# A change to a kernel

A Trainium2 kernel in raw Bass. Each change is traced through the code before it is run; then its result is given, and at the end why.

## The inputs

The reference program's inputs, by name, type and shape:

~~~text
x: float32 [16, 256, 128]
ctx_1024: float32 [16, 1601, 128]
L0_attn_Wq: float32 [128, 128]
L0_attn_bq: float32 [128]
L0_attn_Wk: float32 [128, 128]
L0_attn_bk: float32 [128]
L0_attn_Wv: float32 [128, 128]
L0_attn_bv: float32 [128]
L0_attn_Wo: float32 [128, 128]
L0_attn_bo: float32 [128]
L0_xattn_prefix_k: float32 [10, 128]
L0_xattn_prefix_v: float32 [10, 128]
L0_ffn_wg: float32 [64, 128]
L0_ffn_shared_w1: float32 [768, 128]
L0_ffn_shared_w2: float32 [128, 384]
L0_ffn_expert_w1: float32 [64, 768, 128]
L0_ffn_expert_w2: float32 [64, 128, 384]
~~~

## The kernel

This version passes the check below.

~~~python
from contextlib import ExitStack
import numpy as np
import concourse.bass as bass
from concourse import mybir
F32 = mybir.dt.float32
BF16 = mybir.dt.bfloat16
I32 = mybir.dt.int32
ALU = mybir.AluOpType
ACT = mybir.ActivationFunctionType
AX = mybir.AxisListType
P = 128
BATCHES, SEQ, DIM = 16, 256, 128
TOKENS = BATCHES * SEQ
TILES = TOKENS // P
CTX, PREFIX = 1601, 10
KEYS = CTX + PREFIX
KCH = -(-KEYS // P)
KLAST = KEYS - (KCH - 1) * P
CLAST = CTX - (KCH - 1) * P
EXPERTS, TOPK, CAP, FFN = 64, 8, 160, 384
FCH = FFN // P
SLOTS = EXPERTS * CAP
HALF = CAP // 2
SPARE = CAP
ZROWS = 76
ROW = DIM + EXPERTS + 1
EPS = 1e-5
GROUP = 4
STEP = 4
BANK = 512
FAR = 1.0e6
EW = 2 * FFN + FCH * DIM
C_ID, C_COS, C_SIN, C_MASK = 0, 128, 384, 640
C_TRI, C_BASE, C_END = 1024, 1152, 1216
def constants():
    c = np.zeros((P, C_END), np.float32)
    c[:, C_ID:C_ID + P] = np.eye(P)
    inv = (1.0 / np.float32(10000.0) ** (np.arange(0, DIM, 2, dtype=np.float32) / np.float32(DIM))).astype(np.float32)
    ang = np.repeat(np.arange(SEQ, dtype=np.float32)[:, None] * inv[None, :], 2, axis=-1)
    sign = np.where(np.arange(DIM) % 2 == 0, -1.0, 1.0).astype(np.float32)
    c[:, C_COS:C_COS + SEQ] = np.cos(ang).T
    c[:, C_SIN:C_SIN + SEQ] = np.sin(ang).T * sign[:, None]
    q = np.arange(P)[:, None]
    far = np.float32(-1e30)
    c[:, C_MASK:C_MASK + P] = np.where(np.arange(P)[None] <= q, 0, far)
    c[:, C_MASK + 2 * P:C_MASK + 3 * P] = c[:, C_MASK:C_MASK + P]
    c[:, C_TRI:C_TRI + P] = np.arange(P)[:, None] < np.arange(P)[None]
    c[:, C_BASE:C_BASE + EXPERTS] = np.arange(EXPERTS) * CAP + 1
    return c
def wait(eng, sem, value):
    if isinstance(value, int) and value <= 0:
        return
    eng.wait_ge(sem, value)
def wait_apart(eng, met, sem, value):
    if isinstance(value, int):
        return wait(eng, sem, value)
    value = eng.to_reg(value)
    eng.wait_ge(met, 1)
    eng.wait_ge(sem, value)
class Chain:
    def __init__(self, eng, sem, item, per):
        self.eng, self.sem, self.base, self.per, self.n = eng, sem, item * per, per, 0
    def __call__(self, instruction, met=None):
        instruction.then_inc(self.sem, 1)
        self.n += 1
        if met is not None:
            wait_apart(self.eng, met, self.sem, self.base + self.n)
        else:
            self.eng.wait_ge(self.sem, self.base + self.n)
    def end(self):
        assert self.n == self.per, (self.n, self.per)
def decoder_layer(nc, x, ctxT, ctxN, preT, preV, wqkvo, bcol, bo, wgT, sw, ew, cst, out):
    slots = nc.dram_tensor("slots", [SLOTS, ROW], F32, kind="Internal").ap()
    acc1 = nc.dram_tensor("acc1", [TOKENS + SPARE, DIM], F32, kind="Internal").ap()
    es = ExitStack()
    with es:
        def sb(name, shape, dt=F32):
            return es.enter_context(nc.sbuf_tensor(name, shape, dt))
        def sem(name):
            return es.enter_context(nc.semaphore(name))
        X = sb("X", [P, TILES, DIM])
        x3T = sb("x3T", [P, TOKENS])
        C = sb("C", [P, C_END])
        ident = C[:, C_ID:C_ID + P]
        W = sb("W", [P, 6, DIM])
        bias = sb("bias", [P, 5])
        bo_all = sb("bo_all", [P, DIM])
        WG = sb("WG", [P, EXPERTS])
        SW = sb("SW", [P, EW])
        mhalf = sb("mhalf", [P, 2])
        tri = sb("tri", [P, P], BF16)
        ones = sb("ones", [P, P], BF16)
        st1 = sb("st1", [P, 2 * GROUP, 6])
        mv1 = sb("mv1", [P, 2 * GROUP, 2])
        rs1 = sb("rs1", [P, 2 * GROUP])
        vv1 = sb("vv1", [P, 2 * GROUP])
        xn = sb("xn", [P, 2 * GROUP, DIM])
        xnT = sb("xnT", [P, GROUP, SEQ])
        rc = sb("rc", [P, 2, 2 * SEQ])
        rsn = sb("rsn", [P, 2, 2 * SEQ])
        qk = sb("qk", [P, GROUP, 2 * SEQ])
        v1 = sb("v1", [P, GROUP, SEQ])
        pr = sb("pr", [P, GROUP, 3 * P])
        nm1 = sb("nm1", [P, GROUP, 2])
        sm1 = sb("sm1", [P, GROUP, 2])
        ri1 = sb("ri1", [P, GROUP, 2])
        prT = sb("prT", [P, GROUP, 3 * P])
        oT = sb("oT", [P, GROUP, SEQ])
        KT = sb("KT", [P, 2, KEYS])
        V = sb("V", [P, 2, KCH, DIM])
        st2 = sb("st2", [P, 2, 6])
        mv2 = sb("mv2", [P, 2, 2])
        vv2 = sb("vv2", [P, 2, 2])
        rs2 = sb("rs2", [P, 2, 2])
        q2n = sb("q2n", [P, 2, DIM])
        q2T = sb("q2T", [P, 2, P])
        mx = sb("mx", [P, 2, 2])
        nmx = sb("nmx", [P, 2])
        pe2 = sb("pe2", [P, 2, KEYS])
        sm2 = sb("sm2", [P, 2])
        ri2 = sb("ri2", [P, 2])
        pT = sb("pT", [P, 2, KCH * P])
        st3 = sb("st3", [P, 2, 6])
        mv3 = sb("mv3", [P, 2, 2])
        rows = sb("rows", [P, STEP, ROW])
        x3s = sb("x3s", [P, 2, P])
        nlm = sb("nlm", [P, 2])
        gt = sb("gt", [P, 2, EXPERTS])
        gsum = sb("gsum", [P, 2])
        gri = sb("gri", [P, 2])
        top = sb("top", [P, 2, TOPK])
        left = sb("left", [P, 2, EXPERTS])
        tsum = sb("tsum", [P, 2])
        mask = sb("mask", [P, 2, EXPERTS], BF16)
        before = sb("before", [P, 2, EXPERTS], BF16)
        over = sb("over", [P, EXPERTS])
        slot = sb("slot", [P, EXPERTS])
        slot8 = sb("slot8", [P, TOPK])
        idx = sb("idx", [P, STEP, TOPK], I32)
        blank = sb("blank", [HALF, 2, ROW])
        pe2f = pe2[:, :, :].rearrange("p a b -> p (a b)")
        pTf = pT[:, :, :].rearrange("p a b -> p (a b)")
        sil3 = pe2f[:, 0:FCH * BANK].rearrange("p (j c) -> p j c", j=FCH)
        o3 = pe2f[:, FCH * BANK:FCH * BANK + 2 * BANK].rearrange("p (a n c) -> p a n c", a=2, n=4)
        g3 = pTf[:, 0:2 * FCH * BANK].rearrange("p (a j c) -> p a j c", a=2, j=FCH)
        EWT = sb("EWT", [P, STEP, EW])
        er = sb("er", [HALF, STEP, 2, ROW])
        xeT = sb("xeT", [P, 2, CAP])
        sil4 = sb("sil4", [P, 2, FCH * CAP])
        g4 = sb("g4", [P, 2, FCH * CAP])
        yT = sb("yT", [P, 2, CAP])
        yr = sb("yr", [HALF, STEP, 2, DIM])
        ps = es.enter_context(nc.psum_tensor("ps", [P, 8, BANK], F32))
        s_const = sem("s_const")
        s_kvfix = sem("s_kvfix")
        s_blank = sem("s_blank")
        s_fill = sem("s_fill")
        s_ready = sem("s_ready")
        s_poolc = sem("s_poolc")
        a_x = sem("a_x")
        a_stats = sem("a_stats")
        a_rstd = sem("a_rstd")
        a_xn = sem("a_xn")
        a_xnTp = sem("a_xnTp")
        a_xnT = sem("a_xnT")
        a_qkv = sem("a_qkv")
        a_rope = sem("a_rope")
        a_qk = sem("a_qk")
        a_v = sem("a_v")
        a_sc = sem("a_sc")
        a_max = sem("a_max")
        a_exp = sem("a_exp")
        a_prob = sem("a_prob")
        a_prTp = sem("a_prTp")
        a_prT = sem("a_prT")
        a_oTp = sem("a_oTp")
        a_oT = sem("a_oT")
        a_outp = sem("a_outp")
        a_x1 = sem("a_x1")
        a_c1, a_c2, a_c3 = sem("a_c1"), sem("a_c2"), sem("a_c3")
        k_in = [sem("k_in0"), sem("k_in1")]
        v_in = [sem("v_in0"), sem("v_in1")]
        b_var = sem("b_var")
        b_rs = sem("b_rs")
        b_q2n = sem("b_q2n")
        b_q2Tp = sem("b_q2Tp")
        b_q2T = sem("b_q2T")
        b_sc = sem("b_sc")
        b_max = sem("b_max")
        b_exp = sem("b_exp")
        b_pTp = sem("b_pTp")
        b_pTa = sem("b_pTa")
        b_pTb = sem("b_pTb")
        b_pTd = sem("b_pTd")
        b_pv = sem("b_pv")
        b_x2 = sem("b_x2")
        b_x3n = sem("b_x3n")
        b_x3Tp = sem("b_x3Tp")
        b_x3T = sem("b_x3T")
        b_lg = sem("b_lg")
        b_lmax = sem("b_lmax")
        b_lexp = sem("b_lexp")
        b_mask = sem("b_mask")
        b_rank = sem("b_rank")
        b_rkd = sem("b_rkd")
        b_idx = sem("b_idx")
        b_scat = [sem(f"b_scat{i}") for i in range(STEP)]
        c_ln2, c_x2, c_rt, c_sl, c_mx = (sem(n) for n in ("c_ln2", "c_x2", "c_rt", "c_sl", "c_mx"))
        d_gate = sem("d_gate")
        d_up = sem("d_up")
        d_sil = sem("d_sil")
        d_g = sem("d_g")
        d_y = sem("d_y")
        d_o = sem("d_o")
        d_st = [sem("d_st0"), sem("d_st1")]
        w_in = [sem(f"w_in{i}") for i in range(STEP)]
        r_in = [sem(f"r_in{i}") for i in range(STEP)]
        e_xTp = sem("e_xTp")
        e_xT = sem("e_xT")
        e_h = sem("e_h")
        e_sil = sem("e_sil")
        e_g = sem("e_g")
        e_yTp = sem("e_yTp")
        e_yT = sem("e_yT")
        e_yp = sem("e_yp")
        e_y = sem("e_y")
        e_add = [sem("e_add0"), sem("e_add1")]
        f_add = sem("f_add")
        block = es.enter_context(nc.Block())
        @block.sync
        def _(sp):
            half = TILES // 2
            xt = x.rearrange("(n p) c -> p n c", p=P)
            sp.dma_start(X[:, 0:8, :], xt[:, 0:8, :]).then_inc(s_const, 16)
            sp.dma_start(C[:, :], cst).then_inc(s_const, 16)
            sp.dma_start(W[:, :, :], wqkvo).then_inc(s_const, 16)
            sp.dma_start(bias[:, :], bcol).then_inc(s_const, 16)
            sp.dma_start(bo_all[:, :], bo.to_broadcast([P, DIM])).then_inc(s_const, 16)
            sp.dma_start(X[:, 8:TILES, :], xt[:, 8:TILES, :]).then_inc(s_const, 16)
            sp.dma_start(WG[:, :], wgT).then_inc(s_const, 16)
            sp.dma_start(SW[:, :], sw).then_inc(s_const, 16)
            for p in range(2):
                sp.dma_start(KT[:, p, CTX:KEYS], preT).then_inc(s_kvfix, 16)
                sp.dma_start(V[CLAST:KLAST, p, KCH - 1, :], preV).then_inc(s_kvfix, 16)
            def load_ctx(b, p, after):
                if after:
                    sp.wait_ge(b_sc, 4 * (b - 1))
                sp.dma_start(KT[:, p, 0:CTX], ctxT[b]).then_inc(k_in[p], 16)
                if after:
                    sp.wait_ge(b_pv, 2 * (b - 1))
                whole = (KCH - 1) * P
                src = ctxN[b]
                sp.dma_start(V[:, p, 0:KCH - 1, :], src[0:whole, :].rearrange("(n p) c -> p n c", p=P))\
                    .then_inc(v_in[p], 16)
                sp.dma_start(V[0:CLAST, p, KCH - 1, :], src[whole:CTX, :]).then_inc(v_in[p], 16)
            load_ctx(0, 0, False)
            load_ctx(1, 1, False)
            sp.wait_ge(s_blank, 1)
            for h in range(2):
                sp.dma_start(slots.rearrange("(n h p) c -> h p n c", h=2, p=HALF)[h],
                             blank[:, h, :].unsqueeze(1).to_broadcast([HALF, EXPERTS, ROW])).then_inc(s_fill, 16)
            rest = (TOKENS + SPARE) // ZROWS
            sp.dma_start(acc1.rearrange("(n p) c -> p n c", p=ZROWS),
                         blank[0:ZROWS, 0, 0:DIM].unsqueeze(1).to_broadcast([ZROWS, rest, DIM])).then_inc(s_fill, 16)
            sp.dma_start(out[TOKENS:TOKENS + SPARE, :].rearrange("(h p) c -> p h c", h=2), blank[:, :, 0:DIM])\
                .then_inc(s_fill, 16)
            with sp.Fori(1, BATCHES // 2) as k:
                for p in range(2):
                    load_ctx(2 * k + p, p, True)
            def load_expert(e, i, after):
                if after:
                    sp.wait_ge(e_yTp, e - STEP + 1)
                sp.dma_start(EWT[:, i, :], ew[e]).then_inc(w_in[i], 16)
            def load_rows(e, i):
                sp.dma_start(er[:, i, :, :], slots[bass.ds(e * CAP, CAP), :].rearrange("(h p) c -> p h c", h=2))\
                    .then_inc(r_in[i], 16)
            for i in range(STEP):
                load_expert(i, i, False)
            ov = out[0:TOKENS, :].rearrange("(n p) c -> p n c", p=P)
            with sp.Fori(0, TOKENS // BANK // 2) as k:
                for p in range(2):
                    sp.wait_ge(d_o, 2 * k + p + 1)
                    sp.dma_start(ov[:, bass.ds(8 * k + 4 * p, 4), :], o3[:, p, :, :]).then_inc(d_st[p], 16)
            for i in range(STEP):
                sp.wait_ge(b_scat[i], 16 * TOPK * TILES // STEP)
            for i in range(STEP):
                load_rows(i, i)
            with sp.Fori(1, EXPERTS // STEP) as k:
                for i in range(STEP):
                    load_expert(k * STEP + i, i, True)
                    sp.wait_ge(e_add[i % 2], 32 * (2 * (k - 1) + i // 2 + 1))
                    load_rows(k * STEP + i, i)
        @block.gpsimd
        def _(pool):
            last_slot, last_row = pool.to_reg(SLOTS - 1), pool.to_reg(TOKENS + SPARE - 1)
            pool.memset(ones[:, :], 1.0)
            pool.memset(mhalf[:, :], -0.5)
            pool.memset(vv2[:, :, :], 1.0)
            pool.memset(before[:, :, :], 0.0).then_inc(s_poolc, 1)
            pool.memset(blank[:, :, :], 0.0).then_inc(s_poolc, 1)
            pool.wait_ge(s_poolc, 2)
            pool.iota(blank[:, :, ROW - 1:ROW].bitcast(I32), pattern=[[HALF, 2], [0, 1]], base=TOKENS,
                      channel_multiplier=1).then_inc(s_blank, 1)
            for i in range(STEP):
                pool.iota(rows[:, i, ROW - 1:ROW].bitcast(I32), pattern=[[0, 1]], base=P * (i - STEP),
                          channel_multiplier=1).then_inc(s_poolc, 1)
            pool.wait_ge(s_const, 8 * 16)
            with pool.Fori(0, BATCHES // GROUP) as g:
                for j in range(GROUP):
                    b = g * GROUP + j
                    pool.wait_ge(a_stats, b + 1)
                    pool.tensor_tensor(rs1[:, 2 * j:2 * j + 2], vv1[:, 2 * j:2 * j + 2], mhalf[:, :], ALU.pow)\
                        .then_inc(a_rstd, 1)
                for j in range(GROUP):
                    b = g * GROUP + j
                    pool.wait_ge(a_xn, b + 1)
                    xb = X[:, bass.ds(2 * b, 2), :]
                    pool.tensor_tensor(xb, xb, bo_all[:, :].unsqueeze(1).to_broadcast([P, 2, DIM]), ALU.add)\
                        .then_inc(a_x, 1)
                    pool.wait_ge(a_rope, b + 1)
                    pool.tensor_tensor(qk[:, j, :], rc[:, j % 2, :], rsn[:, j % 2, :], ALU.add).then_inc(a_qk, 1)
            def rstd(t, p):
                pool.wait_ge(b_var, t + 2)
                pool.tensor_tensor(rs2[:, p, :], vv2[:, p, :], mhalf[:, :], ALU.pow).then_inc(b_rs, 1)
            def scatter(t, r, ks):
                wait_apart(pool, s_blank, b_idx, t + 1)
                for k in ks:
                    pool.indirect_dma_start(slots, bass.IndirectOffsetOnAxis(ap=idx[:, r, k:k + 1], axis=0),
                                            rows[:, r, :], None, bounds_check=last_slot, oob_is_err=False)\
                        .then_inc(b_scat[r], 16)
            def period(t, r, k, lo, hi):
                if lo <= 2:
                    rstd(t, r % 2)
                if lo <= 4 <= hi:
                    scatter(t - 4, r, range(TOPK))
            pool.wait_ge(s_fill, 64)
            periods(pool, period)
            def add(e, i, k):
                if not (isinstance(e, int) and e < 2):
                    pool.wait_ge(e_add[i % 2], 32 * (2 * k + i // 2))
                wait_apart(pool, s_blank, e_y, e + 1)
                for h in range(2):
                    acc = out if i % 2 == 0 else acc1
                    pool.indirect_dma_start(
                        acc, bass.IndirectOffsetOnAxis(ap=er[:, i, h, ROW - 1:ROW].bitcast(I32), axis=0),
                        yr[:, i, h, :], None, bounds_check=last_row, oob_is_err=True,
                        compute_op=ALU.add).then_inc(e_add[i % 2], 16)
            for p in range(2):
                pool.wait_ge(d_st[p], 16 * (TOKENS // BANK // 2))
            for i in range(STEP):
                add(i, i, 0)
            with pool.Fori(1, EXPERTS // STEP) as k:
                for i in range(STEP):
                    add(k * STEP + i, i, k)
            for p in range(2):
                pool.wait_ge(e_add[p], 32 * (EXPERTS // 2))
            pool.dma_start(out[0:TOKENS, :].rearrange("(p r) c -> p (r c)", p=P),
                           acc1[0:TOKENS, :].rearrange("(p r) c -> p (r c)", p=P),
                           accum_op=ALU.add, max_dma_last_dim=4096).then_inc(f_add, 16)
            pool.wait_ge(f_add, 16)
        @block.tensor
        def _(pe):
            pe.wait_ge(s_const, 8 * 16)
            mm, tr = pe.matmul, pe.transpose
            with pe.Fori(0, BATCHES // GROUP) as g:
                for j in range(GROUP):
                    b = g * GROUP + j
                    pe.wait_ge(a_xn, b + 1)
                    if j < 2:
                        pe.wait_ge(a_x1, b - j)
                    else:
                        pe.wait_ge(a_xnT, b - 1)
                    tr(ps[:, j % 2, 0:P], xn[:, 2 * j, :], ident)
                    tr(ps[:, j % 2, P:2 * P], xn[:, 2 * j + 1, :], ident).then_inc(a_xnTp, 1)
                for j in range(GROUP):
                    b = g * GROUP + j
                    pe.wait_ge(a_xnT, b + 1)
                    if j >= 2:
                        pe.wait_ge(a_rope, b - 1)
                        pe.wait_ge(a_v, b - 1)
                    for w, (bank, col) in enumerate([(2, 0), (4, 0), (2, SEQ), (4, SEQ)]):
                        mm(ps[:, bank + j % 2, col:col + SEQ], W[:, w, :], xnT[:, j, :], start=True, stop=True)
                    for i in range(2):
                        last = mm(ps[:, 6 + j % 2, i * P:(i + 1) * P], xnT[:, j, i * P:(i + 1) * P], W[:, 4, :],
                                  start=True, stop=True)
                    last.then_inc(a_qkv, 1)
                for j in range(GROUP):
                    b = g * GROUP + j
                    pe.wait_ge(a_qk, b + 1)
                    if j == 0:
                        pe.wait_ge(a_rope, b + GROUP)
                    if j >= 2:
                        pe.wait_ge(a_max, b - 1)
                    mm(ps[:, 2 + j % 2, 0:P], qk[:, j, 0:P], qk[:, j, SEQ:SEQ + P], start=True, stop=True)
                    mm(ps[:, 2 + j % 2, P:3 * P], qk[:, j, P:2 * P], qk[:, j, SEQ:2 * SEQ], start=True,
                       stop=True).then_inc(a_sc, 1)
                for j in range(GROUP):
                    b = g * GROUP + j
                    pe.wait_ge(a_prob, b + 1)
                    if j >= 2:
                        pe.wait_ge(a_prT, b - 1)
                    for i in range(3):
                        last = tr(ps[:, 4 + j % 2, i * P:(i + 1) * P], pr[:, j, i * P:(i + 1) * P], ident)
                    last.then_inc(a_prTp, 1)
                for j in range(GROUP):
                    b = g * GROUP + j
                    pe.wait_ge(a_prT, b + 1)
                    if j == 0:
                        pe.wait_ge(a_v, b + GROUP)
                    if j >= 2:
                        pe.wait_ge(a_oT, b - 1)
                    o = ps[:, 6 + j % 2, :]
                    mm(o[:, 0:SEQ], v1[:, j, 0:P], prT[:, j, 0:SEQ], start=True, stop=False)
                    mm(o[:, P:SEQ], v1[:, j, P:SEQ], prT[:, j, SEQ:3 * P], start=False, stop=True).then_inc(a_oTp, 1)
                for j in range(GROUP):
                    b = g * GROUP + j
                    pe.wait_ge(a_oT, b + 1)
                    if j >= 2:
                        pe.wait_ge(a_x1, b - 1)
                    for i in range(2):
                        last = mm(ps[:, j % 2, i * P:(i + 1) * P], oT[:, j, i * P:(i + 1) * P], W[:, 5, :],
                                  start=True, stop=True)
                    last.then_inc(a_outp, 1)
            def period(t, r, k, lo, hi):
                p = r % 2
                o = 1 - p
                batch = (r // 2) % 2
                if lo <= 0 <= hi:
                    wait(pe, b_q2T, t + 1)
                    wait(pe, b_exp, t)
                    if p == 0:
                        pe.wait_ge(k_in[batch], 16 * (k + 1))
                    for i in range(4):
                        c0, c1 = i * BANK, min(KEYS, (i + 1) * BANK)
                        last = mm(ps[:, i, 0:c1 - c0], q2T[:, p, :], KT[:, batch, c0:c1], start=True, stop=True)
                        if i % 2:
                            last.then_inc(b_sc, 1)
                if lo <= 3 <= hi:
                    wait(pe, b_mask, t - 2)
                    wait(pe, b_lexp, t - 2)
                    mm(ps[:, 7, 0:EXPERTS], tri[:, :], mask[:, o, :], start=True, stop=False)
                    mm(ps[:, 7, 0:EXPERTS], ones[:, :], before[:, o, :], start=False, stop=True).then_inc(b_rank, 1)
                def transposed(gr):
                    wait(pe, b_exp, t)
                    if gr == 1:
                        wait(pe, b_pTd, 2 * (t - 1))
                    if gr == 2:
                        wait(pe, b_pTa, t)
                    if gr == 3:
                        wait(pe, b_pTb, t)
                    for n in range(4 * gr, min(KCH, 4 * gr + 4)):
                        w = P if n < KCH - 1 else KLAST
                        last = tr(ps[0:w, 4 + gr % 2, (n % 4) * P:(n % 4 + 1) * P], pe2[:, o, n * P:n * P + w], ident)
                    last.then_inc(b_pTp, 1)
                def values(n0, n1):
                    for n in range(n0, n1):
                        w = P if n < KCH - 1 else KLAST
                        last = mm(ps[:, 6, 0:DIM], pT[0:w, o, n * P:(n + 1) * P], V[0:w, vb, n, :],
                                  start=(n == 0), stop=(n == KCH - 1))
                    return last
                vb = (((r + STEP - 1) % STEP) // 2) % 2
                if lo <= 1 <= hi:
                    transposed(0)
                    transposed(1)
                if lo <= 2 <= hi:
                    wait(pe, b_x3n, t - 1)
                    wait(pe, b_rkd, t - 2)
                    tr(ps[:, 7, 0:P], rows[:, (r + 2) % STEP, 0:DIM], ident).then_inc(b_x3Tp, 1)
                if lo <= 1 <= hi:
                    transposed(2)
                    transposed(3)
                    wait(pe, b_x2, t - 1)
                    if o == 0:
                        pe.wait_ge(v_in[vb], 32 * (k + 1))
                    wait(pe, b_pTa, t)
                    wait(pe, b_pTb, t)
                    values(0, 8)
                if lo <= -1 <= hi:
                    wait(pe, b_q2n, t + 2)
                    if lo <= 1 <= hi:
                        wait(pe, b_pTd, 2 * t - 1)
                    tr(ps[:, 4, 0:P], q2n[:, o, :], ident).then_inc(b_q2Tp, 1)
                if lo <= 2 <= hi:
                    wait(pe, b_x3T, t - 1)
                    mm(ps[:, 7, 0:EXPERTS], x3s[:, p, :], WG[:, :], start=True, stop=True).then_inc(b_lg, 1)
                if lo <= 1 <= hi:
                    wait(pe, b_pTd, 2 * t)
                    values(8, KCH).then_inc(b_pv, 1)
            pe.wait_ge(a_x1, BATCHES)
            pe.wait_ge(s_kvfix, 64)
            pe.wait_ge(s_ready, 1)
            pe.wait_ge(s_poolc, 2)
            periods(pe, period)
            def up3(c, p):
                for j in range(FCH):
                    if not (isinstance(c, int) and c == 0):
                        pe.wait_ge(d_g, 3 * c - FCH + j + 1)
                    for bank, f, s in ((3 + j, FFN + j * P, d_gate), (j, j * P, d_up)):
                        mm(ps[:, bank, :], SW[:, f:f + P], x3T[:, bass.ds(c * BANK, BANK)],
                           start=True, stop=True).then_inc(s, 1)
            def down3(c, p):
                pe.wait_ge(d_g, 3 * c + 3)
                if not (isinstance(c, int) and c < 2):
                    pe.wait_ge(d_o, c - 1)
                for i in range(4):
                    for j in range(FCH):
                        last = mm(ps[:, 6 + p, i * P:(i + 1) * P], g3[:, p, j, i * P:(i + 1) * P],
                                  SW[:, 2 * FFN + j * DIM:2 * FFN + (j + 1) * DIM],
                                  start=(j == 0), stop=(j == FCH - 1))
                last.then_inc(d_y, 1)
            pe.wait_ge(b_x3T, TILES)
            pe.wait_ge(b_lexp, TILES)
            pe.wait_ge(b_rkd, TILES)
            up3(0, 0)
            up3(1, 1)
            down3(0, 0)
            with pe.Fori(1, TOKENS // BANK // 2) as k:
                for p in range(2):
                    up3(2 * k + p, p)
                    down3(2 * k + p - 1, 1 - p)
            down3(TOKENS // BANK - 1, 1)
            def step(e, i, k, lo, hi):
                p = i % 2
                if lo <= 0 <= hi:
                    pe.wait_ge(e_xT, e + 1)
                    pe.wait_ge(w_in[i], 16 * (k + 1))
                    if not (isinstance(e, int) and e < 2):
                        pe.wait_ge(e_g, e - 1)
                    for f0, bank in ((FFN, 3), (0, 1)):
                        for j in range(FCH):
                            last = mm(ps[:, bank + p, j * CAP:(j + 1) * CAP], EWT[:, i, f0 + j * P:f0 + (j + 1) * P],
                                      xeT[:, p, :], start=True, stop=True)
                        last.then_inc(e_h, 1)
                if lo <= 1 <= hi:
                    pe.wait_ge(e_g, e)
                    if not (isinstance(e, int) and e < 2):
                        pe.wait_ge(e_yT, e - 1)
                    w = EWT[:, (i - 1) % STEP, 2 * FFN:]
                    for j in range(FCH):
                        last = mm(ps[:, 5, 0:CAP], w[:, j * DIM:(j + 1) * DIM], g4[:, 1 - p, j * CAP:(j + 1) * CAP],
                                  start=(j == 0), stop=(j == FCH - 1))
                    last.then_inc(e_yTp, 1)
                if lo <= 2 <= hi:
                    pe.wait_ge(e_yT, e - 1)
                    if not (isinstance(e, int) and e < 3):
                        pe.wait_ge(e_y, e - 2)
                    for h in range(2):
                        last = tr(ps[0:HALF, 6, h * P:(h + 1) * P], yT[:, p, h * HALF:(h + 1) * HALF], ident)
                    last.then_inc(e_yp, 1)
                if lo <= -1 <= hi:
                    i1 = (i + 1) % STEP
                    pe.wait_ge(r_in[i1], 16 * (k + 1 + (i + 1) // STEP))
                    if not (isinstance(e, int) and e < 0):
                        pe.wait_ge(e_xT, e + 1)
                    for h in range(2):
                        last = tr(ps[:, 0, h * HALF:(h + 1) * HALF], er[:, i1, h, 0:DIM], ident[0:HALF, 0:HALF])
                    last.then_inc(e_xTp, 1)
            pe.wait_ge(d_o, TOKENS // BANK)
            steps(pe, step)
        @block.scalar
        def _(act):
            act.wait_ge(s_const, 8 * 16)
            with act.Fori(0, BATCHES // GROUP) as g:
                for j in range(GROUP):
                    b = g * GROUP + j
                    act.wait_ge(a_xnTp, b + 1)
                    act.activation(xnT[:, j, :], ps[:, j % 2, 0:SEQ], ACT.Copy).then_inc(a_xnT, 1)
                for j in range(GROUP):
                    b = g * GROUP + j
                    act.wait_ge(a_qkv, b + 1)
                    act.activation(v1[:, j, :], ps[:, 6 + j % 2, 0:SEQ], ACT.Copy).then_inc(a_v, 1)
                for j in range(GROUP):
                    b = g * GROUP + j
                    act.wait_ge(a_max, b + 1)
                    for i, (c0, c1) in enumerate(((0, P), (P, 3 * P))):
                        last = act.activation(pr[:, j, c0:c1], pr[:, j, c0:c1], ACT.Exp, bias=nm1[:, j, i:i + 1],
                                              accum_out=sm1[:, j, i:i + 1])
                    last.then_inc(a_exp, 1)
                for j in range(GROUP):
                    b = g * GROUP + j
                    act.wait_ge(a_prTp, b + 1)
                    act.activation(prT[:, j, :], ps[:, 4 + j % 2, 0:3 * P], ACT.Copy).then_inc(a_prT, 1)
                for j in range(GROUP):
                    b = g * GROUP + j
                    act.wait_ge(a_oTp, b + 1)
                    act.activation(oT[:, j, :], ps[:, 6 + j % 2, 0:SEQ], ACT.Identity, bias=bias[:, 4:5])\
                        .then_inc(a_oT, 1)
            def period(t, r, k, lo, hi):
                p, o = r % 2, 1 - r % 2
                if lo <= 1 <= hi:
                    for gr, s in ((0, b_pTa), (1, b_pTb)):
                        wait(act, b_pTp, 4 * (t - 1) + gr + 1)
                        wait(act, b_pv, t - 2)
                        act.activation(pT[:, o, gr * BANK:(gr + 1) * BANK], ps[:, 4 + gr, :], ACT.Copy).then_inc(s, 1)
                if lo <= 2 <= hi:
                    wait(act, b_x3Tp, t - 1)
                    act.activation(x3s[:, p, :], ps[:, 7, 0:P], ACT.Copy)
                    act.activation(x3T[:, bass.ds((t - 2) * P, P)], ps[:, 7, 0:P], ACT.Copy).then_inc(b_x3T, 1)
                if lo <= 0 <= hi:
                    wait(act, b_max, t + 1)
                    wait(act, b_pTp, 4 * (t - 1))
                    act.activation(pe2[:, p, :], ps[:, 0:4, :].rearrange("p a b -> p (a b)")[:, 0:KEYS], ACT.Exp,
                                   bias=nmx[:, p:p + 1], accum_out=sm2[:, p:p + 1]).then_inc(b_exp, 1)
                if lo <= -1 <= hi:
                    wait(act, b_q2Tp, t + 2)
                    act.activation(q2T[:, o, :], ps[:, 4, 0:P], ACT.Copy).then_inc(b_q2T, 1)
                if lo <= 2 <= hi:
                    wait(act, b_lmax, t - 1)
                    act.activation(gt[:, p, :], ps[:, 7, 0:EXPERTS], ACT.Exp, bias=nlm[:, p:p + 1],
                                   accum_out=gsum[:, p:p + 1]).then_inc(b_lexp, 1)
            periods(act, period)
            def silu3(c):
                for j in range(FCH):
                    act.wait_ge(d_gate, 3 * c + j + 1)
                    if not (isinstance(c, int) and c == 0):
                        act.wait_ge(d_g, 3 * c - FCH + j + 1)
                    act.activation(sil3[:, j, :], ps[:, 3 + j, :], ACT.Silu).then_inc(d_sil, 1)
            silu3(0)
            with act.Fori(1, TOKENS // BANK) as c:
                silu3(c)
            def step(e, i, k, lo, hi):
                p = i % 2
                if lo <= 0 <= hi:
                    act.wait_ge(e_h, 2 * e + 1)
                    act.activation(sil4[:, p, :], ps[:, 3 + p, 0:FCH * CAP], ACT.Silu).then_inc(e_sil, 1)
                if lo <= 1 <= hi:
                    act.wait_ge(e_yTp, e)
                    if not (isinstance(e, int) and e < 3):
                        act.wait_ge(e_yp, e - 2)
                    act.activation(yT[:, 1 - p, :], ps[:, 5, 0:CAP], ACT.Copy).then_inc(e_yT, 1)
                if lo <= -1 <= hi:
                    act.wait_ge(e_xTp, e + 2)
                    act.activation(xeT[:, 1 - p, :], ps[:, 0, 0:CAP], ACT.Copy).then_inc(e_xT, 1)
            steps(act, step)
        @block.vector
        def _(dve):
            def tile_of(t):
                return X[:, bass.ds(t, 1), :].rearrange("p a c -> p (a c)")
            dve.wait_ge(s_const, 8 * 16)
            dve.tensor_copy(tri[:, :], C[:, C_TRI:C_TRI + P]).then_inc(s_ready, 1)
            dve.wait_ge(s_poolc, 2 + STEP)
            with dve.Fori(0, BATCHES // GROUP) as g:
                for j in range(GROUP):
                    b = g * GROUP + j
                    ch = Chain(dve, a_c1, b, 2)
                    for i in range(2):
                        last = dve.bn_stats(st1[:, 2 * j + i, :], tile_of(2 * b + i))
                    ch(last, s_ready)
                    for i in range(2):
                        last = dve.bn_aggr(mv1[:, 2 * j + i, :], st1[:, 2 * j + i, :])
                    ch(last)
                    ch.end()
                    dve.tensor_scalar(vv1[:, 2 * j:2 * j + 2], mv1[:, 2 * j:2 * j + 2, 1], EPS, None, ALU.add)\
                        .then_inc(a_stats, 1)
                for j in range(GROUP):
                    b = g * GROUP + j
                    dve.wait_ge(a_rstd, b + 1)
                    for i in range(2):
                        n = 2 * j + i
                        last = dve.tensor_scalar(xn[:, n, :], tile_of(2 * b + i),
                                                 mv1[:, n, 0:1], rs1[:, n:n + 1], ALU.subtract, ALU.mult)
                    last.then_inc(a_xn, 1)
                for j in range(GROUP):
                    b = g * GROUP + j
                    dve.wait_ge(a_qkv, b + 1)
                    if j >= 2:
                        dve.wait_ge(a_qk, b - 1)
                    for w in range(2):
                        cols = slice(w * SEQ, (w + 1) * SEQ)
                        dve.scalar_tensor_tensor(rc[:, j % 2, cols], ps[:, 2 + j % 2, cols], bias[:, 2 * w:2 * w + 1],
                                                 C[:, C_COS:C_COS + SEQ], ALU.add, ALU.mult)
                        last = dve.scalar_tensor_tensor(rsn[:, j % 2, cols], ps[:, 4 + j % 2, cols],
                                                        bias[:, 2 * w + 1:2 * w + 2], C[:, C_SIN:C_SIN + SEQ],
                                                        ALU.add, ALU.mult)
                    last.then_inc(a_rope, 1)
                for j in range(GROUP):
                    b = g * GROUP + j
                    dve.wait_ge(a_sc, b + 1)
                    ch = Chain(dve, a_c2, b, 1)
                    ch(dve.scalar_tensor_tensor(pr[:, j, :], ps[:, 2 + j % 2, 0:3 * P], float(DIM) ** -0.5,
                                                C[:, C_MASK:C_MASK + 3 * P], ALU.mult, ALU.add))
                    ch.end()
                    dve.tensor_reduce(nm1[:, j, 0:1], pr[:, j, 0:P], AX.X, ALU.max, negate=True)
                    dve.tensor_reduce(nm1[:, j, 1:2], pr[:, j, P:3 * P], AX.X, ALU.max, negate=True).then_inc(a_max, 1)
                for j in range(GROUP):
                    b = g * GROUP + j
                    dve.wait_ge(a_exp, b + 1)
                    ch = Chain(dve, a_c3, b, 1)
                    ch(dve.reciprocal(ri1[:, j, :], sm1[:, j, :]))
                    ch.end()
                    dve.tensor_scalar(pr[:, j, 0:P], pr[:, j, 0:P], ri1[:, j, 0:1], None, ALU.mult)
                    dve.tensor_scalar(pr[:, j, P:3 * P], pr[:, j, P:3 * P], ri1[:, j, 1:2], None, ALU.mult)\
                        .then_inc(a_prob, 1)
                for j in range(GROUP):
                    b = g * GROUP + j
                    dve.wait_ge(a_outp, b + 1)
                    dve.wait_ge(a_x, b + 1)
                    xb = X[:, bass.ds(2 * b, 2), :].rearrange("p a c -> p (a c)")
                    dve.tensor_tensor(xb, ps[:, j % 2, 0:SEQ], xb, ALU.add).then_inc(a_x1, 1)
            def period(t, r, k, lo, hi):
                p, o = r % 2, 1 - r % 2
                if lo <= 2 <= hi:
                    wait(dve, b_pv, t - 1)
                    ch = Chain(dve, c_x2, t - 2, 3)
                    ch(dve.reciprocal(ri2[:, p:p + 1], sm2[:, p:p + 1]))
                    dve.scalar_tensor_tensor(tile_of(t - 2), ps[:, 6, 0:DIM], ri2[:, p:p + 1], tile_of(t - 2),
                                             ALU.mult, ALU.add).then_inc(b_x2, 1)
                    wait_apart(dve, s_ready, b_x2, t - 1)
                    ch(dve.bn_stats(st3[:, p, :], tile_of(t - 2)), s_ready)
                    ch(dve.bn_aggr(mv3[:, p, :], st3[:, p, :]))
                    ch.end()
                    last = dve.tensor_scalar(vv2[:, p, 0:1], mv3[:, p, 1:2], EPS, None, ALU.add)
                if lo <= -1 <= hi:
                    ch = Chain(dve, c_ln2, t + 1, 2)
                    ch(dve.bn_stats(st2[:, o, :], tile_of(t + 1)), s_ready)
                    ch(dve.bn_aggr(mv2[:, o, :], st2[:, o, :]))
                    ch.end()
                    last = dve.tensor_scalar(vv2[:, p, 1:2], mv2[:, o, 1:2], EPS, None, ALU.add)
                if lo <= 2:
                    last.then_inc(b_var, 1)
                    dve.wait_ge(b_rs, t + 2)
                if lo <= 2 <= hi:
                    rw = (r + 2) % STEP
                    wait(dve, b_scat[rw], 16 * TOPK * (k if r >= 2 else k - 1))
                    tok = rows[:, rw, ROW - 1:ROW].bitcast(I32)
                    dve.tensor_scalar(tok, tok, float(STEP * P), None, ALU.add)
                    dve.tensor_scalar(rows[:, rw, 0:DIM], tile_of(t - 2), mv3[:, p, 0:1], rs2[:, p, 0:1],
                                      ALU.subtract, ALU.mult).then_inc(b_x3n, 1)
                if lo <= -1 <= hi:
                    wait(dve, b_q2Tp, t)
                    dve.tensor_scalar(q2n[:, o, :], tile_of(t + 1), mv2[:, o, 0:1], rs2[:, p, 1:2],
                                      ALU.subtract, ALU.mult).then_inc(b_q2n, 1)
                if lo <= 3 <= hi:
                    rw = (r + 1) % STEP
                    wait(dve, b_lexp, t - 2)
                    ch = Chain(dve, c_rt, t - 3, 7)
                    ch(dve.reciprocal(gri[:, o:o + 1], gsum[:, o:o + 1]))
                    ch(dve.tensor_scalar(gt[:, o, :], gt[:, o, :], gri[:, o:o + 1], None, ALU.mult), s_ready)
                    ch(dve.max(top[:, o, :], gt[:, o, :]), s_ready)
                    ch(dve.match_replace(left[:, o, :], top[:, o, :], gt[:, o, :], -1.0))
                    ch(dve.tensor_scalar(mask[:, o, :], left[:, o, :], 0.0, None, ALU.is_lt))
                    wait(dve, b_rank, t - 3)
                    wait(dve, b_mask, t - 3)
                    dve.tensor_tensor(before[:, p, :], before[:, o, :], mask[:, o, :], ALU.add).then_inc(b_mask, 1)
                    ch(dve.tensor_reduce(tsum[:, o:o + 1], top[:, o, :], AX.X, ALU.add))
                    ch(dve.reciprocal(tsum[:, o:o + 1], tsum[:, o:o + 1]))
                    ch.end()
                    dve.tensor_scalar(rows[:, rw, DIM:DIM + EXPERTS], gt[:, o, :], tsum[:, o:o + 1], None, ALU.mult)
                if lo <= 0 <= hi:
                    ch = Chain(dve, c_mx, t, 1)
                    wait(dve, b_sc, 2 * t + 1)
                    flat = ps[:, 0:4, :].rearrange("p a b -> p (a b)")
                    dve.tensor_reduce(mx[:, p, 0:1], flat[:, 0:2 * BANK], AX.X, ALU.max)
                    wait(dve, b_sc, 2 * t + 2)
                    ch(dve.tensor_reduce(mx[:, p, 1:2], flat[:, 2 * BANK:KEYS], AX.X, ALU.max))
                    ch.end()
                    dve.tensor_reduce(nmx[:, p:p + 1], mx[:, p, :], AX.X, ALU.max, negate=True).then_inc(b_max, 1)
                if lo <= 3 <= hi:
                    rw = (r + 1) % STEP
                    wait(dve, b_rank, t - 2)
                    ch = Chain(dve, c_sl, t - 3, 3)
                    dve.tensor_scalar(over[:, :], ps[:, 7, 0:EXPERTS], float(CAP), FAR, ALU.is_ge, ALU.mult)
                    dve.tensor_tensor(slot[:, :], ps[:, 7, 0:EXPERTS], C[:, C_BASE:C_BASE + EXPERTS], ALU.add)\
                        .then_inc(b_rkd, 1)
                    wait(dve, b_rkd, t - 2)
                    ch(dve.tensor_tensor(slot[:, :], slot[:, :], over[:, :], ALU.add))
                    ch(dve.tensor_tensor(slot[:, :], slot[:, :], mask[:, o, :], ALU.mult), s_ready)
                    ch(dve.max(slot8[:, :], slot[:, :]))
                    ch.end()
                    dve.tensor_scalar(idx[:, rw, :], slot8[:, :], -1.0, None, ALU.add).then_inc(b_idx, 1)
                if lo <= 1 <= hi:
                    wait(dve, b_pv, t - 2)
                    wait(dve, b_pTp, 4 * (t - 1) + 3)
                    dve.tensor_copy(pT[:, o, 2 * BANK:3 * BANK], ps[:, 4, :]).then_inc(b_pTd, 1)
                    wait(dve, b_pTp, 4 * (t - 1) + 4)
                    dve.tensor_copy(pT[0:KLAST, o, 3 * BANK:3 * BANK + P], ps[0:KLAST, 5, 0:P]).then_inc(b_pTd, 1)
                if lo <= 2 <= hi:
                    wait(dve, b_lg, t - 1)
                    dve.tensor_reduce(nlm[:, p:p + 1], ps[:, 7, 0:EXPERTS], AX.X, ALU.max, negate=True)\
                        .then_inc(b_lmax, 1)
            periods(dve, period)
            def mul3(c, p):
                for j in range(FCH):
                    dve.wait_ge(d_sil, 3 * c + j + 1)
                    dve.wait_ge(d_up, 3 * c + j + 1)
                    if not (isinstance(c, int) and c < 2):
                        dve.wait_ge(d_y, c - 1)
                    dve.tensor_tensor(g3[:, p, j, :], sil3[:, j, :], ps[:, j, :], ALU.mult).then_inc(d_g, 1)
            def sum3(c, p):
                dve.wait_ge(d_y, c + 1)
                if not (isinstance(c, int) and c < 2):
                    dve.wait_ge(d_st[p], 16 * (c // 2))
                dve.tensor_tensor(o3[:, p, :, :].rearrange("p a c -> p (a c)"), ps[:, 6 + p, :],
                                  X[:, bass.ds(4 * c, 4), :].rearrange("p a c -> p (a c)"), ALU.add).then_inc(d_o, 1)
            mul3(0, 0)
            mul3(1, 1)
            sum3(0, 0)
            with dve.Fori(1, TOKENS // BANK // 2) as k:
                for p in range(2):
                    mul3(2 * k + p, p)
                    c = 2 * k + p - 1
                    dve.wait_ge(d_y, c + 1)
                    if p == 0:
                        dve.wait_ge(d_st[1], 16 * (k - 1))
                    else:
                        dve.wait_ge(d_st[0], 16 * k)
                    dve.tensor_tensor(o3[:, 1 - p, :, :].rearrange("p a c -> p (a c)"), ps[:, 7 - p, :],
                                      X[:, bass.ds(4 * c, 4), :].rearrange("p a c -> p (a c)"), ALU.add)\
                        .then_inc(d_o, 1)
            sum3(TOKENS // BANK - 1, 1)
            def step(e, i, k, lo, hi):
                p = i % 2
                if lo <= 0 <= hi:
                    dve.wait_ge(e_sil, e + 1)
                    dve.wait_ge(e_h, 2 * e + 2)
                    if not (isinstance(e, int) and e < 2):
                        dve.wait_ge(e_yTp, e - 1)
                    dve.tensor_tensor(g4[:, p, :], sil4[:, p, :], ps[:, 1 + p, 0:FCH * CAP], ALU.mult).then_inc(e_g, 1)
                if lo <= 2 <= hi:
                    i2 = (i + 2) % STEP
                    dve.wait_ge(e_yp, e - 1)
                    if not (isinstance(e, int) and e < STEP + 2):
                        dve.wait_ge(e_add[p], 32 * (2 * k + i // 2 - 2))
                    gate = er[:, i2, :, bass.ds(e + (DIM - 2), 1)].to_broadcast([HALF, 2, DIM])
                    dve.tensor_tensor(yr[:, i2, :, :], ps[0:HALF, 6, 0:2 * DIM].rearrange("p (h c) -> p h c", h=2),
                                      gate, ALU.mult).then_inc(e_y, 1)
            steps(dve, step)
def periods(eng, period):
    period(-1, STEP - 1, -1, -1, -1)
    for t in range(STEP):
        period(t, t, 0, -1, t)
    with eng.Fori(1, TILES // STEP - 1) as k:
        for r in range(STEP):
            period(k * STEP + r, r, k, -1, 4)
    for t in range(TILES - STEP, TILES + 4):
        period(t, t % STEP, t // STEP, -1 if t < TILES - 1 else t - TILES + 1, 4)
def steps(eng, step):
    step(-1, STEP - 1, -1, -1, -1)
    for e in range(STEP):
        step(e, e, 0, -1, e)
    with eng.Fori(1, EXPERTS // STEP - 1) as k:
        for i in range(STEP):
            step(k * STEP + i, i, k, -1, 2)
    for e in range(EXPERTS - STEP, EXPERTS + 2):
        step(e, e % STEP, e // STEP, -1 if e < EXPERTS - 1 else e - EXPERTS + 1, 2)
def kernel(x, ctx_1024, L0_attn_Wq, L0_attn_bq, L0_attn_Wk, L0_attn_bk, L0_attn_Wv, L0_attn_bv, L0_attn_Wo,
           L0_attn_bo, L0_xattn_prefix_k, L0_xattn_prefix_v, L0_ffn_wg, L0_ffn_shared_w1, L0_ffn_shared_w2,
           L0_ffn_expert_w1, L0_ffn_expert_w2):
    import concourse.bacc as bacc
    from concourse.bass_utils import run_bass_kernel_spmd
    def lay(a):
        return np.ascontiguousarray(a)
    def packed(w1, w2):
        lead = w1.shape[:-2]
        a = np.swapaxes(w1, -1, -2)
        b = np.swapaxes(w2, -1, -2).reshape(*lead, FCH, P, DIM)
        b = np.moveaxis(b, -3, -2).reshape(*lead, P, FCH * DIM)
        return lay(np.concatenate([a, b], axis=-1))
    swap = np.arange(DIM) ^ 1
    x, ctx = np.asarray(x), np.asarray(ctx_1024)
    Wq, Wk, Wv, Wo = (np.asarray(w) for w in (L0_attn_Wq, L0_attn_Wk, L0_attn_Wv, L0_attn_Wo))
    bq, bk, bv, bo = (np.asarray(w) for w in (L0_attn_bq, L0_attn_bk, L0_attn_bv, L0_attn_bo))
    arrays = {
        "x": lay(x.reshape(TOKENS, DIM)),
        "ctxT": lay(ctx.transpose(0, 2, 1)),
        "ctxN": lay(ctx),
        "preT": lay(np.asarray(L0_xattn_prefix_k).T),
        "preV": lay(np.asarray(L0_xattn_prefix_v)),
        "wqkvo": lay(np.stack([Wq, Wq[:, swap], Wk, Wk[:, swap], Wv, Wo], axis=1)),
        "bcol": lay(np.stack([bq, bq[swap], bk, bk[swap], bv], axis=1)),
        "bo": lay(bo.reshape(1, DIM)),
        "wgT": lay(np.asarray(L0_ffn_wg).T),
        "sw": packed(np.asarray(L0_ffn_shared_w1), np.asarray(L0_ffn_shared_w2)),
        "ew": packed(np.asarray(L0_ffn_expert_w1), np.asarray(L0_ffn_expert_w2)),
        "cst": constants(),
    }
    nc = bacc.Bacc("TRN2", target_bir_lowering=False, num_devices=1)
    args = [nc.dram_tensor(n, a.shape, mybir.dt.from_np(a.dtype), kind="ExternalInput").ap() for n, a in arrays.items()]
    out = nc.dram_tensor("out", [TOKENS + SPARE, DIM], F32, kind="ExternalOutput").ap()
    decoder_layer(nc, *args, out)
    r = run_bass_kernel_spmd(nc, [arrays], core_ids=[0])
    return r.results[0]["out"][0:TOKENS].reshape(BATCHES, SEQ, DIM)
~~~

## The check

Each version is built for the chip and then run in the instruction-level simulator with its race detector on. The run must end, and the outputs must be finite and agree with the reference within bounds. A version can fail by a data race, a semaphore race, a deadlock, NaN or inf, wrong values, a read of memory that it has not written, or a refusal by the build. The simulator fills memory that was never written with NaN and refuses most reads of bytes that still belong to an earlier tile. The race detector takes semaphore waits and drains, with what follows from them, as order. Queue order serves between TensorE's matmuls and transposes, except in the row-tile case below; on another engine it does not order a compute instruction's write after an earlier compute instruction's read, whatever the distance. It also counts as data races, when nothing orders them, two engines on one PSUM bank and 32-partition quadrant, reads included; two matmuls from different row tiles of one tiling mode into one bank and quadrant; and two Pool instructions in which different Q7 cores both read or both write the same 16 partitions, the cores being counted from each operand's start partition. A wait on an engine's compute instruction covers its earlier compute instructions. Most reads of SBUF or PSUM bytes last written under another tensor's name are refused, padding included.

## Change 1, to the kernel above

~~~diff
--- before.py
+++ after.py
@@ -112,6 +112,7 @@
         mv2 = sb("mv2", [P, 2, 2])
         vv2 = sb("vv2", [P, 2, 2])
         rs2 = sb("rs2", [P, 2, 2])
+        rtmp = sb("rtmp", [P, 2])
         q2n = sb("q2n", [P, 2, DIM])
         q2T = sb("q2T", [P, 2, P])
         mx = sb("mx", [P, 2, 2])
@@ -145,6 +146,8 @@
         g3 = pTf[:, 0:2 * FCH * BANK].rearrange("p (a j c) -> p a j c", a=2, j=FCH)
         EWT = sb("EWT", [P, STEP, EW])
         er = sb("er", [HALF, STEP, 2, ROW])
+        tok4 = sb("tok4", [HALF, STEP, 2])
+        gate4 = sb("gate4", [HALF, STEP, 2])
         xeT = sb("xeT", [P, 2, CAP])
         sil4 = sb("sil4", [P, 2, FCH * CAP])
         g4 = sb("g4", [P, 2, FCH * CAP])
@@ -180,8 +183,6 @@
         a_c1, a_c2, a_c3 = sem("a_c1"), sem("a_c2"), sem("a_c3")
         k_in = [sem("k_in0"), sem("k_in1")]
         v_in = [sem("v_in0"), sem("v_in1")]
-        b_var = sem("b_var")
-        b_rs = sem("b_rs")
         b_q2n = sem("b_q2n")
         b_q2Tp = sem("b_q2Tp")
         b_q2T = sem("b_q2T")
@@ -205,7 +206,7 @@
         b_rkd = sem("b_rkd")
         b_idx = sem("b_idx")
         b_scat = [sem(f"b_scat{i}") for i in range(STEP)]
-        c_ln2, c_x2, c_rt, c_sl, c_mx = (sem(n) for n in ("c_ln2", "c_x2", "c_rt", "c_sl", "c_mx"))
+        c_ln2, c_x2, c_rs, c_rt, c_sl, c_mx = (sem(n) for n in ("c_ln2", "c_x2", "c_rs", "c_rt", "c_sl", "c_mx"))
         d_gate = sem("d_gate")
         d_up = sem("d_up")
         d_sil = sem("d_sil")
@@ -217,6 +218,7 @@
         r_in = [sem(f"r_in{i}") for i in range(STEP)]
         e_xTp = sem("e_xTp")
         e_xT = sem("e_xT")
+        e_row = sem("e_row")
         e_h = sem("e_h")
         e_sil = sem("e_sil")
         e_g = sem("e_g")
@@ -288,7 +290,8 @@
             with sp.Fori(1, EXPERTS // STEP) as k:
                 for i in range(STEP):
                     load_expert(k * STEP + i, i, True)
-                    sp.wait_ge(e_add[i % 2], 32 * (2 * (k - 1) + i // 2 + 1))
+                    sp.wait_ge(e_xTp, (k - 1) * STEP + i + 1)
+                    sp.wait_ge(e_row, (k - 1) * STEP + i + 1)
                     load_rows(k * STEP + i, i)
         @block.gpsimd
         def _(pool):
@@ -319,9 +322,6 @@
                         .then_inc(a_x, 1)
                     pool.wait_ge(a_rope, b + 1)
                     pool.tensor_tensor(qk[:, j, :], rc[:, j % 2, :], rsn[:, j % 2, :], ALU.add).then_inc(a_qk, 1)
-            def rstd(t, p):
-                pool.wait_ge(b_var, t + 2)
-                pool.tensor_tensor(rs2[:, p, :], vv2[:, p, :], mhalf[:, :], ALU.pow).then_inc(b_rs, 1)
             def scatter(t, r, ks):
                 wait_apart(pool, s_blank, b_idx, t + 1)
                 for k in ks:
@@ -329,8 +329,6 @@
                                             rows[:, r, :], None, bounds_check=last_slot, oob_is_err=False)\
                         .then_inc(b_scat[r], 16)
             def period(t, r, k, lo, hi):
-                if lo <= 2:
-                    rstd(t, r % 2)
                 if lo <= 4 <= hi:
                     scatter(t - 4, r, range(TOPK))
             pool.wait_ge(s_fill, 64)
@@ -342,7 +340,7 @@
                 for h in range(2):
                     acc = out if i % 2 == 0 else acc1
                     pool.indirect_dma_start(
-                        acc, bass.IndirectOffsetOnAxis(ap=er[:, i, h, ROW - 1:ROW].bitcast(I32), axis=0),
+                        acc, bass.IndirectOffsetOnAxis(ap=tok4[:, i, h:h + 1].bitcast(I32), axis=0),
                         yr[:, i, h, :], None, bounds_check=last_row, oob_is_err=True,
                         compute_op=ALU.add).then_inc(e_add[i % 2], 16)
             for p in range(2):
@@ -697,6 +695,18 @@
                     dve.wait_ge(a_x, b + 1)
                     xb = X[:, bass.ds(2 * b, 2), :].rearrange("p a c -> p (a c)")
                     dve.tensor_tensor(xb, ps[:, j % 2, 0:SEQ], xb, ALU.add).then_inc(a_x1, 1)
+            def root2(t, p, variances):
+                ch = Chain(dve, c_rs, t + 1, 12)
+                v, y, a = vv2[:, p, :], rs2[:, p, :], rtmp[:, :]
+                ch(variances)
+                ch(dve.tensor_scalar(y.bitcast(I32), v.bitcast(I32), 1, None, ALU.logical_shift_right))
+                dve.tensor_scalar(v, v, -0.5, None, ALU.mult)
+                ch(dve.tensor_scalar(y.bitcast(I32), y.bitcast(I32), -1.0, float(0x5F3759DF), ALU.mult, ALU.add))
+                for _ in range(3):
+                    ch(dve.tensor_tensor(a, y, y, ALU.mult))
+                    ch(dve.tensor_tensor(a, a, v, ALU.mult))
+                    ch(dve.scalar_tensor_tensor(y, a, 1.5, y, ALU.add, ALU.mult))
+                ch.end()
             def period(t, r, k, lo, hi):
                 p, o = r % 2, 1 - r % 2
                 if lo <= 2 <= hi:
@@ -717,8 +727,7 @@
                     ch.end()
                     last = dve.tensor_scalar(vv2[:, p, 1:2], mv2[:, o, 1:2], EPS, None, ALU.add)
                 if lo <= 2:
-                    last.then_inc(b_var, 1)
-                    dve.wait_ge(b_rs, t + 2)
+                    root2(t, p, last)
                 if lo <= 2 <= hi:
                     rw = (r + 2) % STEP
                     wait(dve, b_scat[rw], 16 * TOPK * (k if r >= 2 else k - 1))
@@ -811,6 +820,12 @@
             def step(e, i, k, lo, hi):
                 p = i % 2
                 if lo <= 0 <= hi:
+                    if not (isinstance(e, int) and e < STEP):
+                        dve.wait_ge(e_add[p], 32 * (2 * k + i // 2 - 1))
+                    dve.wait_ge(r_in[i], 16 * (k + 1))
+                    dve.tensor_copy(tok4[:, i, :], er[:, i, :, ROW - 1])
+                    dve.tensor_copy(gate4[:, i, :], er[:, i, :, bass.ds(e + DIM, 1)].rearrange("p h a -> p (h a)"))\
+                        .then_inc(e_row, 1)
                     dve.wait_ge(e_sil, e + 1)
                     dve.wait_ge(e_h, 2 * e + 2)
                     if not (isinstance(e, int) and e < 2):
@@ -821,7 +836,7 @@
                     dve.wait_ge(e_yp, e - 1)
                     if not (isinstance(e, int) and e < STEP + 2):
                         dve.wait_ge(e_add[p], 32 * (2 * k + i // 2 - 2))
-                    gate = er[:, i2, :, bass.ds(e + (DIM - 2), 1)].to_broadcast([HALF, 2, DIM])
+                    gate = gate4[:, i2, :].unsqueeze(2).to_broadcast([HALF, 2, DIM])
                     dve.tensor_tensor(yr[:, i2, :, :], ps[0:HALF, 6, 0:2 * DIM].rearrange("p (h c) -> p h c", h=2),
                                       gate, ALU.mult).then_inc(e_y, 1)
             steps(dve, step)
~~~

### Trace

1. The diff, hunk by hunk.
- `rtmp` [P,2] is added; `tok4` and `gate4` [HALF,STEP,2] are added.
- Semaphores `b_var` and `b_rs` go; `c_rs` and `e_row` come.
- SP: the reload of `er` waits on `e_xTp` and `e_row` instead of `e_add`.
- Pool: `rstd` and its call go; the add offsets come from `tok4`.
- DVE: `root2` computes rs2 from vv2 by an integer guess and three Newton rounds; `period` calls it.
- DVE `step`: copies of token and gate out of `er`, increment `e_row`; `gate` comes from `gate4`.

2. Space. The new tensors take 8 + 32 + 32 bytes per partition. The large tensors (X, x3T, EWT, V, pT, KT, pe2 and the rest) come to roughly 196 KB against about 208 KiB usable, so the growth is harmless.

3. Chain count in `root2`. `ch(variances)`, the shift, the affine step and 3×3 Newton steps make 1+1+1+9 = 12, which equals `per`. Base is `(t+1)*12`. Calls occur under `lo <= 2`. The head gives t = -1..3, the loop goes on without a gap, and the tail has lo = t-31 from t = 31, so the last call is t = 33. At t = -1 base is 0. The values agree.

4. Order inside `root2`. `dve.tensor_scalar(v, v, -0.5, ...)` has no increment of its own, but it follows the waited shift, and the next `ch` wait covers it because a wait on an engine's compute instruction covers its earlier compute instructions. Each Newton step is waited. `rtmp` is next rewritten only after the waited last read. The Trainium skill's VectorE page says a same-engine read after write needs a semaphore; each dependent pair here has one.

5. Arithmetic on a normal variance. v = 1.0 has bits 0x3F800000; shifted, 0x1FC00000. Then -1 × that + 0x5F3759DF, rounded in fp32 by at most some tens of units, is about 0x3F7759DF, i.e. 0.966. With v now -0.5, `y*(1.5 + y*y*v)` is the right Newton form and converges to 1. A used column comes out right.

6. Is every column of vv2 fresh when `root2` reads it? `root2` always takes both columns: `v, y, a = vv2[:, p, :], ...`. Column 0 is written only under `lo <= 2 <= hi`, column 1 only under `lo <= -1 <= hi`. Pool's `pool.memset(vv2[:, :, :], 1.0)` filled the gaps for the old code, where pow did not modify vv2. The new `dve.tensor_scalar(v, v, -0.5, None, ALU.mult)` writes back in place.
- t = -1: r = 3, p = 1, hi = -1. Column 1 is written; column 0 is 1.0. After the call vv2[:,1,0] = -0.5.
- t = 0: p = 0, hi = 0. Column 0 is 1.0 and gives a finite result; it becomes -0.5.
- t = 1: p = 1, hi = 1. Column 1 is written; column 0 is not, and holds -0.5 from t = -1.
- t = 2: hi = 2, column 0 is written from there on.

7. Following t = 1, column 0. Bits of -0.5 are 0xBF000000; the logical shift gives 0x5F800000. The affine step gives 0x5F375A00 (the fp32 rounding of the constant) minus 0x5F800000 = -0x48A600. As int32 this is 0xFFB75A00: sign 1, exponent field 0xFF, mantissa not zero. Read as fp32 that is NaN. An arithmetic shift would not save it: 0xDF800000 negated and added gives 0x7FB75A00, also NaN.

8. Is that NaN read as a float? The first Newton step is `tensor_tensor(a, y, y, ALU.mult)` on fp32 y, so NaN enters an arithmetic instruction and goes to `rtmp` and rs2[:,1,0] on every partition. It depends on no input data and no schedule.

9. Does it reach an output? rs2[:,p,0] is read only under `lo <= 2 <= hi`; at t = 1 that branch is off, and at t = 3 the column is recomputed from a new variance. The output therefore stays finite; the NaN exists on the way only.

10. The tail. t = 31: lo = 0, p = 1, so column 1 is stale from t = 29, holding -0.5 × variance: again negative, and shift and subtract give a NaN pattern for ordinary variances. t = 32, p = 0 likewise from t = 30. t = 33 sees a twice-scaled positive value.

11. Waits removed with `b_var`/`b_rs`. They carried only the Pool round trip. rs2 and vv2 are now made and read by DVE alone; the memset of vv2 is ordered by `dve.wait_ge(s_poolc, 2 + STEP)`. The rewrite of rs2[:,p] at t+2 comes after many waited chains, such as `c_mx` and `c_ln2`, that cover the reads at t.

12. `er` reload. New load of expert e+4 waits `e_xTp` (PE transposes done) and `e_row` at e+1. The only other readers of `er` are the two copies, the second of which increments `e_row` and covers the first. `r_in[i]` ≥ 16(k+1) cannot be met by a later load, as that load needs `e_row` of this trip.

13. Reuse of `tok4`. At e = 4 (k = 1, i = 0) the wait is 32·(2+0-1) = 32 on `e_add[0]`, the add of expert 0; at e = 7, `e_add[1]` ≥ 64, the adds of 1 and 3. Those adds need `e_y` of e-4, made at step e-2, so no cycle forms. `e_y` also follows the copies on DVE, so Pool's offset reads see them. The gate column `e + DIM` is expert e's, and its reader two steps later waits `e_yp`, reached through PE's `e_g` wait after the copy. Token bits copied as fp32 are subnormals; the skill's account of fp32 ADD on subnormal bit patterns speaks for their being kept.

14. Weighing. The certain event is the NaN of steps 6 to 8, in the second cross-attention tile, before the expert part is reached. Nothing earlier in the changed code fails. The remaining doubt is whether a NaN in an unused column counts, since the output stays finite; a check that refuses NaN on the way would stop there. The forecast is NaN, first met in `root2` at t = 1.

Verdict before the run: it produces NaN or inf (chance of passing: 17 in 100).

### Result

The version produced NaN or inf.

~~~text
NonfiniteError: rs2 has 128 nan elements, 50%
~~~

## Trying a fix

Steps 6 to 8 find it: the in-place product leaves -0.5 in column 0 of `vv2[:, 1, :]`, and t = 1 turns it into NaN. The message's 128 elements are one per partition; 50% is one of the two columns of the view of `rs2`. Step 10 gives the tail's twin.

~~~diff
--- before.py
+++ after.py
@@ -113,5 +113,5 @@
         vv2 = sb("vv2", [P, 2, 2])
         rs2 = sb("rs2", [P, 2, 2])
-        rtmp = sb("rtmp", [P, 2])
+        rtmp = sb("rtmp", [P, 2, 2])
         q2n = sb("q2n", [P, 2, DIM])
         q2T = sb("q2T", [P, 2, P])
@@ -698,12 +698,12 @@
             def root2(t, p, variances):
                 ch = Chain(dve, c_rs, t + 1, 12)
-                v, y, a = vv2[:, p, :], rs2[:, p, :], rtmp[:, :]
+                v, y, a, m = vv2[:, p, :], rs2[:, p, :], rtmp[:, 0, :], rtmp[:, 1, :]
                 ch(variances)
                 ch(dve.tensor_scalar(y.bitcast(I32), v.bitcast(I32), 1, None, ALU.logical_shift_right))
-                dve.tensor_scalar(v, v, -0.5, None, ALU.mult)
+                dve.tensor_scalar(m, v, -0.5, None, ALU.mult)
                 ch(dve.tensor_scalar(y.bitcast(I32), y.bitcast(I32), -1.0, float(0x5F3759DF), ALU.mult, ALU.add))
                 for _ in range(3):
                     ch(dve.tensor_tensor(a, y, y, ALU.mult))
-                    ch(dve.tensor_tensor(a, a, v, ALU.mult))
+                    ch(dve.tensor_tensor(a, a, m, ALU.mult))
                     ch(dve.scalar_tensor_tensor(y, a, 1.5, y, ALU.add, ALU.mult))
                 ch.end()
~~~

`vv2` now keeps its memset 1.0 or an earlier positive variance, so every guess has a positive exponent, in the tail too. The product in `rtmp` is covered by the next `ch` wait, and its last read is waited before the next call. The count stays 12; `rtmp` grows by 8 bytes. The expert part, not reached before, is the main risk: its `e_row`, `r_in` and `e_add` orders appear closed when recounted. Chance of passing: 86 in 100.

The patched version passed the check.

The patched version passed the check, which bears out the cause and shows that no second fault lay behind it in the simulator; it was not run on a chip. The patch cures the fault: `vv2` is only read in `root2`. It adds no wait and gives up no part of the change, only 8 bytes per partition in `rtmp`. The code shows no other place to mend.

## Why change 1 failed

The deciding rule comes from the code: an operand must not be modified in place where a later trip reads a part of it that was not rewritten in between and needs the value from before the modification. In the kernel before the change Pool's pow wrote `rs2` and left `vv2` alone, so the idle column kept 1.0 or an earlier true variance, and its root stayed finite.

On a chip (not run) the result is likely unharmed: the bad column of `rs2` is read only in branches that are off then, and it is recomputed before use.

The trace in hindsight. Steps 6 to 8 decided it; the bit arithmetic of step 7 recounts exactly. Step 10 is false in "give a NaN pattern for ordinary variances": the guess is a NaN pattern only where the stale value lies between about -0.932 and -0.233, a variance of roughly 0.47 to 1.86. Variance 2 gives -1.0, then 0xFF775A00, finite though its square overflows; variance 0.2 gives a positive subnormal. The tail therefore depends on data, while t = 1 does not. The result settles step 14's doubt: here the NaN in the unused column counts, since the first Newton step reads it as a float. The other counts hold: 12 chain links, last `root2` call at t = 33, `e_add` waits of 32 and 64. The patched version keeps the new `er`, `tok4` and `gate4` code and passes, in line with steps 12 and 13.

To carry over. When an operation that left its input alone is replaced by one that scales the input in place, check every trip on which part of that input is not rewritten, above all the first trips and the tail of a software pipeline.
